# A change to a kernel

A Trainium2 kernel in raw Bass. Each change is traced through the code before it is run; then its result is given, and at the end why.

## The inputs

The reference program's inputs, by name, type and shape:

~~~text
x: float32 [512, 512]
src: int32 [8192]
dst: int32 [8192]
edge_attr_8: float32 [8192, 8]
L0_gnn_Wq: float32 [512, 512]
L0_gnn_bq: float32 [512]
L0_gnn_Wk: float32 [512, 512]
L0_gnn_bk: float32 [512]
L0_gnn_Wv: float32 [512, 512]
L0_gnn_bv: float32 [512]
L0_gnn_Wo: float32 [512, 512]
L0_gnn_bo: float32 [512]
L0_gnn_ln1_g: float32 [512]
L0_gnn_ln1_b: float32 [512]
L0_gnn_ln2_g: float32 [512]
L0_gnn_ln2_b: float32 [512]
L0_gnn_W1: float32 [512, 1024]
L0_gnn_b1: float32 [1024]
L0_gnn_W2: float32 [1024, 512]
L0_gnn_b2: float32 [512]
L1_gnn_W_l: float32 [512, 512]
L1_gnn_b_l: float32 [512]
L1_gnn_W_r: float32 [512, 512]
L1_gnn_gamma: float32 [512]
L1_gnn_beta: float32 [512]
L2_gnn_W1: float32 [512, 1024]
L2_gnn_b1: float32 [1024]
L2_gnn_W2: float32 [1024, 512]
L2_gnn_b2: float32 [512]
L3_gnn_eps: float32 []
L3_gnn_W1: float32 [512, 512]
L3_gnn_b1: float32 [512]
L3_gnn_W2: float32 [512, 512]
L3_gnn_b2: float32 [512]
L3_gnn_gamma: float32 [512]
L3_gnn_beta: float32 [512]
~~~

## The kernel

This version passes the check below. Parts that the changes do not touch are left out, as marked.

~~~python
# ... lines 1 to 3 stand in the diff
ALU = mybir.AluOpType
# ... lines 5 to 10 stand in the diff
U32 = mybir.dt.uint32
P = 128
N = 512
D = 512
F = 1024
H = 8
DH = D // H
E = 8192
NT = N // P
FT = F // P
ET = E // P
BS = 16
NB = N // BS
BT = 3
# ... lines 25 to 34 left out
TINY = 1e-37
COLS = {}
for _name, _tiles in (("bq", NT), ("bk", NT), ("ln1_g", NT), ("ln1_b", NT), ("ln2_g", NT), ("ln2_b", NT),
                      ("b1_0", FT), ("b_l", NT), ("gamma1", NT), ("beta1", NT), ("b1_2", FT), ("b1_3", NT)):
# ... lines 39 to 65 stand in the diff
        idx_src = sb("idx_src", [P, ET], I32)
        idx_dst = sb("idx_dst", [P, ET], I32)
        src_i = sb("src_i", [P, ET], I32)
        src_f = sb("src_f", [P, ET])
# ... lines 70 to 76 left out
        ident = sb("ident", [P, P])
        ident_b = sb("ident_b", [P, P], BF16)
        before = sb("before", [P, P])
        loop_i = sb("loop_i", [P, P])
# ... lines 81 to 95 left out
        gin_c = sb("gin_c", [P, 1])
# ... lines 97 to 102 left out
        dinv_c = sb("dinv_c", [P, NT])
# ... lines 104 to 115 left out
        c2 = wslot[:, 0, :, :]
# ... lines 117 to 120 left out
        rcnt_bc = wpart_f[:, 0:N]
        dinv_bc = wpart_f[:, N:2 * N]
        srec = z_sb[:, :, :].rearrange("p t n -> p (t n)")[:, GT * H:GT * (H + REC)].rearrange(
            "p (g r) -> p g r", r=REC)
        wide_b = wide[:, :, :].rearrange("p a n -> p (a n)").bitcast(BF16)
        w_ring = wide_b[:, 0:2 * BT * 3 * P].rearrange("p (s k c) -> p s k c", s=2 * BT, k=3)
        d_ring = wide_b[:, 2 * BT * 3 * P:2 * BT * (3 * P + N)].rearrange("p (s n) -> p s n", s=2 * BT)
        no_edge = wide_b[:, 0:NT * N].rearrange("p (t n) -> p t n", t=NT)
# ... lines 129 to 142 stand in the diff
        def rowp(name):
            return row_bc[:, ROWS.index(name), :]
        bank = [ctx.enter_context(nc.psum_tensor(f"bank{i}", [P, 512], F32)) for i in range(8)]
# ... lines 146 to 153 stand in the diff
            "rows_made", "tiles_made",
# ... lines 155 to 166 stand in the diff
            sp.wait_ge(S["bias_in"], 16)
            sp.dma_start(x_sb[:, :, :], k_major(x)).then_inc(S["x_in"], 16)
            sp.dma_start(wslot[:, 0, :, :], k_major(wq)).then_inc(S["wq_in"], 16)
            sp.dma_start(wslot[:, 1, :, :], k_major(wk)).then_inc(S["wk_in"], 16)
            sp.dma_start(wslot[:, 2, :, :], k_major(wv)).then_inc(S["wv_in"], 16)
            sp.dma_start(row_bc[:, 0, :], rows[0:1, :].partition_broadcast(P)).then_inc(S["bv_in"], 16)
            sp.wait_ge(S["empties"], 1)
            def clear():
                sp.dma_start(sorted_d[:, :].rearrange("(p s g) r -> p s (g r)", p=P, s=4),
                             empty.unsqueeze(1).broadcast_to([P, 4, GT * REC // 4])).then_inc(S["cleared"], 16)
            clear()
            sp.wait_ge(S["cleared"], 16)
            sp.sem_inc(S["table_ready"], 1)
            sp.dma_start(wslot[:, 3, :, :], k_major(wo)).then_inc(S["wo_in"], 16)
            sp.wait_ge(S["turned"], NT)
            sp.wait_ge(S["earlier_ready"], 1)
            rounds = sp.value_load(rounds_i[0:1, 0:1], min_val=1, max_val=E // CAP + 1)
            with nc.sync.Fori(0, rounds) as r:
                sp.wait_ge(S["round_built"], r + 1)
                sp.wait_ge(S["scattered"], 16 * ET * r + 16 * ET)
                sp.dma_start(srec.rearrange("p g r -> p (g r)"),
                             sorted_d[:, :].rearrange("(p g) r -> p (g r)", p=P)).then_inc(S["srec_in"], 16)
                sp.wait_ge(S["srec_in"], 16 * r + 16)
                clear()
                sp.wait_ge(S["cleared"], 16 * r + 32)
                sp.sem_inc(S["table_ready"], 1)
            sp.wait_ge(S["round_built"], rounds + 1)
            sp.wait_ge(S["b_ready"], rounds * NB + 2)
            for n in range(1, len(ROWS)):
# ... lines 196 to 211 stand in the diff
            sp.wait_ge(S["out_done"], 16 * NT)
        @block.gpsimd
        def _(pool):
            nc.gpsimd.memset(empty, -1.0).then_inc(S["empties"], 1)
            nc.gpsimd.iota(iota_i[:, :], [[1, N]], base=0, channel_multiplier=0).then_inc(S["pool_order"], 1)
            nc.gpsimd.memset(keep, 1.0).then_inc(S["kept"], 1)
            nc.gpsimd.memset(ident[:, :], 0.0).then_inc(S["pool_order"], 1)
            nc.gpsimd.memset(ones[:, :], 1.0).then_inc(S["pool_order"], 1)
            pool.wait_ge(S["pool_order"], 3)
            nc.gpsimd.affine_select(out=ident[:, :], in_=ident[:, :], compare_op=ALU.not_equal, fill=1.0,
                                    base=0, pattern=[[-1, P]], channel_multiplier=1).then_inc(S["consts"], 1)
            nc.gpsimd.affine_select(out=before[:, :], in_=ones[:, :], compare_op=ALU.is_gt, fill=0.0,
                                    base=0, pattern=[[1, P]], channel_multiplier=-1).then_inc(S["consts"], 1)
# ... lines 225 to 232 left out
            with nc.gpsimd.Fori(0, rounds) as r:
# ... lines 234 to 242 left out
                pool.sem_inc(S["rest_steps"], 1)
                def split(n, ins):
                    ins.then_inc(S["rest_steps"], 1)
                    pool.wait_ge(S["rest_steps"], r * 7 + 2 * n)
                    pool.sem_inc(S["rest_steps"], 1)
# ... lines 248 to 251 left out
                nc.gpsimd.tensor_tensor(wpart[:, f, 2, :], wrest[:, f, :], wpart[:, f, 1, :], ALU.subtract
                                        ).then_inc(S["rest_split"], 1)
                with nc.gpsimd.Fori(0, NB // 2) as i:
                    for u in range(2):
                        pool.wait_ge(S["b_out"], r * NB + i * 2 + (u + 3))
                        part = stage[:, u, :]
                        at = bass.ds(i * (2 * BS) + u * BS, BS)
                        nc.gpsimd.tensor_tensor(c2[:, :, at], c2[:, :, at],
                                                part[:, NT * P:].rearrange("p (t i) -> p t i", i=BS), ALU.add)
                        nc.gpsimd.tensor_tensor(big[:, :, at], big[:, :, at],
                                                part[:, 0:NT * P].rearrange("p (a i) -> p a i", i=BS), ALU.add
                                                ).then_inc(S["b_ready"], 1)
            pool.wait_ge(S["b_ready"], rounds * NB + 2)
            for h in range(H):
                for t in range(NT if h < H - 1 else NT // 2):
# ... lines 267 to 288 stand in the diff
            act.dma_start(idx_dst[:, :], dst.rearrange("(p t) -> p t", p=P)).then_inc(S["dst_in"], 16)
            act.dma_start(att_b[:, :, :], bias.rearrange("(p t) h -> p t h", p=P)).then_inc(S["bias_in"], 16)
            act.dma_start(col[:, :], cols).then_inc(S["cols_in"], 16)
            act.dma_start(gin_c[:, :], eps.rearrange("(a b) -> a b", a=1).partition_broadcast(P)
                          ).then_inc(S["eps_in"], 16)
            def ln_std(n, t):
                act.wait_ge(S["ln_var"], n * NT + t + 1)
                nc.scalar.activation(std[:, t:t + 1], mv[:, t, 1:2], ACT.Sqrt, bias=eps_c[:, 0:1]
                                     ).then_inc(S["ln_std"], 1)
            def ln_relu(n, to, done):
                for t in range(NT):
                    ln_std(n, t)
# ... lines 301 to 313 stand in the diff
            nc.scalar.activation(rec[:, :, 2:REC], att_b[:, :, :], ACT.Exp).then_inc(S["weights_exp"], 1)
            act.wait_ge(S["eps_column"], 1)
            ln_relu(0, h_sb, "h_ready")
            for t in range(NT):
                ln_std(1, t)
# ... lines 319 to 325 stand in the diff
                nc.scalar.activation(q_t[:, t, :], bank[4 + t][:, :], ACT.Identity, bias=bq8[:, t:t + 1],
                                     scale=DH ** -0.5).then_inc(S["q_ready"], 1)
            for t in range(NT):
                act.wait_ge(S["k_mm"], t + 1)
                nc.scalar.activation(k_t[:, t, :], bank[t][:, :], ACT.Identity, bias=colp("bk", t)
# ... lines 331 to 335 left out
            with nc.scalar.Fori(0, rounds) as r:
                with nc.scalar.Fori(0, NB // 2) as i:
                    for u in range(2):
# ... lines 339 to 341 left out
                        nc.scalar.copy(stage[:, u, 0:NT * P], bank[4 + u][:, :]).then_inc(S["b_out"], 1)
            def exps(h):
                for t in range(NT):
                    act.wait_ge(S["lowered"], h * NT + t + 1)
                    nc.scalar.activation(score[h % 3][:, t, :], score[h % 3][:, t, :], ACT.Exp
                                         ).then_inc(S["e_ready"], 1)
            for h in range(H):
                for t in range(NT):
                    act.wait_ge(S["st_mm"], h * NT + t + 1)
                    if h >= 3:
                        act.wait_ge(S["p_ready"], (h - 3) * NT + t + 1)
                    if h == 0:
                        act.wait_ge(S["b_ready"], rounds * NB + 2)
                    nc.scalar.copy(score[h % 3][:, t, :], bank[t][:, :]).then_inc(S["score_ready"], 1)
                if h == 0:
                    for t in range(NT):
                        act.wait_ge(S["c2_turned"], t + 1)
                        nc.scalar.copy(c1[:, t, :], bank[4 + t][:, :]).then_inc(S["c1_ready"], 1)
                if h >= 2:
                    exps(h - 2)
            exps(H - 2)
            exps(H - 1)
# ... lines 364 to 379 stand in the diff
                                     ).then_inc(S["lin1_ready"], 1)
                act.wait_ge(S["bn_var"], t + 1)
                nc.scalar.activation(std[:, t:t + 1], mv[:, t, 1:2], ACT.Sqrt, bias=eps_c[:, 0:1]
                                     ).then_inc(S["bn_std"], 1)
                act.wait_ge(S["bn_coef"], t + 1)
# ... lines 385 to 393 stand in the diff
                nc.scalar.activation(z_sb[:, t, :], bank[4 + t][:, :], ACT.Identity, scale=dinv_c[:, t:t + 1]
                                     ).then_inc(S["gcn2_ready"], 1)
# ... lines 396 to 405 stand in the diff
        @block.vector
        def _(dve):
            order = [0]
            def link(ins):
                order[0] += 1
                ins.then_inc(S["vector_order"], 1)
                dve.wait_ge(S["vector_order"], order[0])
            def mark(ins):
                order[0] += 1
# ... lines 415 to 420 stand in the diff
            def ln_coef(n, t, divided=False):
                c = slice(t, t + 1)
                dve.wait_ge(S["ln_std"], n * NT + t + 1)
                link(nc.vector.reciprocal(rstd[:, c], std[:, c]))
                if divided:
                    link(nc.vector.tensor_tensor(rstd[:, c], rstd[:, c], dinv_c[:, c], ALU.mult))
                nc.vector.scalar_tensor_tensor(out=shift[:, c], in0=mv[:, t, 0:1], scalar=-1.0, in1=rstd[:, c],
                                               op0=ALU.mult, op1=ALU.mult).then_inc(S["ln_coef"], 1)
            def ln_plain(n, t, source):
                dve.wait_ge(S["ln_coef"], n * NT + t + 1)
                nc.vector.tensor_scalar(z_sb[:, t, :], source[:, t, :], rstd[:, t:t + 1], shift[:, t:t + 1],
                                        ALU.mult, ALU.add).then_inc(S["z_ready"], 1)
# ... lines 433 to 474 left out
            def make_rows(base):
                at = [0]
# ... lines 477 to 510 left out
            half = NT * H // 2
# ... lines 512 to 565 left out
            nc.vector.tensor_reduce(deg[:, :], c2, AX.X, ALU.add).then_inc(S["deg_ready"], 1)
# ... lines 567 to 602 left out
            for n in range(H + 3):
# ... lines 604 to 609 left out
                if n == H + 1:
                    for t in range(NT // 2, NT):
                        dve.wait_ge(S["e_ready"], (H - 1) * NT + t + 1)
                        p = big[:, t * H + H - 1, :]
                        nc.vector.tensor_tensor(p, score[(H - 1) % 3][:, t, :], p, ALU.mult
                                                ).then_inc(S["last_p_ready"], 1)
                if n == H + 2:
                    dve.wait_ge(S["deg_mm"], 1)
                    nc.vector.tensor_copy(dinv_bc[:, :], bank[0][:, :]).then_inc(S["deg_ready"], 1)
# ... lines 619 to 624 left out
            settle()
            for t in range(NT):
                dve.wait_ge(S["wo_mm"], t + 1)
                link(nc.vector.tensor_tensor(h_sb[:, t, :], bank[4 + t][:, :], h_sb[:, t, :], ALU.add))
                moments(t, h_sb, "ln_var")
# ... lines 630 to 658 stand in the diff
                moments(t, z_sb, "bn_var")
                dve.wait_ge(S["bn_std"], t + 1)
                link(nc.vector.reciprocal(rstd[:, c], std[:, c]))
                link(nc.vector.tensor_tensor(rstd[:, c], rstd[:, c], colp("gamma1", t), ALU.mult))
                link(nc.vector.scalar_tensor_tensor(out=shift[:, c], in0=mv[:, t, 0:1], scalar=-1.0,
# ... lines 664 to 692 stand in the diff
                link(nc.vector.tensor_tensor(h_sb[:, t, :], bank[4 + t][:, :], rowp("b2_3"), ALU.add))
                moments(t, h_sb, "ln_var")
                dve.wait_ge(S["ln_var"], 6 * NT + t + 1)
                mark(nc.vector.scalar_tensor_tensor(out=z_sb[:, t, :], in0=h_sb[:, t, :], scalar=mv[:, t, 0:1],
                                                    in1=rowp("gamma3"), op0=ALU.subtract, op1=ALU.mult))
# ... lines 698 to 703 left out
        def _(pe):
            def tile(ap, t):
                return ap[:, t * P:(t + 1) * P]
            def turn(source, first, done):
                for c in range(NT):
                    for t in range(NT):
                        last = nc.tensor.transpose(tile(bank[first + c], t), tile(source[:, t, :], c), ident[:, :])
                    last.then_inc(S[done], 1)
            def turn_by_row(source, first, ready, base, done):
                for t in range(NT):
                    pe.wait_ge(S[ready], base + t + 1)
                    for c in range(NT):
# ... lines 716 to 729 stand in the diff
                        if ready and m == 0:
                            pe.wait_ge(S[ready], base + k + 1)
                        last = nc.tensor.matmul(bank[b][:, :], tile(a, m), r, start=(k == 0),
                                                stop=(k == len(lhs) - 1))
                    last.then_inc(S[done], 1)
            def ks(a, n=NT):
                return [a[:, k, :] for k in range(n)]
            lo, hi = (0, 1, 2, 3), (4, 5, 6, 7)
# ... lines 738 to 744 left out
            pe.wait_ge(S["wq_in"], 16)
            pe.wait_ge(S["earlier_ready"], 1)
            product(hi, ks(wslot[:, 0, :, :]), ks(t_sb), "q_mm", "t_ready")
            pe.wait_ge(S["wk_in"], 16)
            product(lo, ks(wslot[:, 1, :, :]), ks(t_sb), "k_mm")
            pe.wait_ge(S["wv_in"], 16)
# ... lines 751 to 755 left out
            with nc.tensor.Fori(0, rounds) as r:
                with nc.tensor.Fori(0, NB // 2) as i:
                    for u in range(2):
                        pe.wait_ge(S["b_out"], r * NB + i * 2 + (u + 1))
                        for q in range(BT):
                            slot = u * BT + q
                            pe.wait_ge(S["wd_ready"], r * GT + i * (2 * BT) + (slot + 1))
                            for j in range(NT):
                                to = tile(d_ring[:, slot, :], j)
# ... lines 765 to 768 left out
                                last = nc.tensor.matmul(bank[6 + u][:, j * BS:(j + 1) * BS], to, own_hot[:, bass.ds(i * (2 * BT) + slot, 1), :],
# ... lines 770 to 786 left out
            def peaks_turned(h):
# ... lines 788 to 792 left out
                for t in range(NT):
                    last = nc.tensor.transpose(tile(bank[4], t), tile(peak[:, 2 * (h % 2), :], t), ident[:, :])
# ... lines 795 to 801 left out
            def weighted(h):
# ... lines 803 to 807 left out
                for m in range(NT):
                    o = bank[6 + h % 2][:, m * (DH + 1):(m + 1) * (DH + 1)]
                    for t in range(NT):
                        last = nc.tensor.matmul(o, tile(big[:, t * H + h, :], m), v_sb[:, t, h, :],
                                                start=(t == 0), stop=(t == NT - 1))
                last.then_inc(S["pv_mm"], 1)
            for n in range(H + 3):
# ... lines 815 to 822 left out
                if n == H + 1:
                    pe.wait_ge(S["score_ready"], H * NT)
                    for k in range(NT):
                        last = nc.tensor.matmul(bank[0][:, :], ones[:, :], c1[:, k, :], start=(k == 0),
                                                stop=(k == NT - 1))
                    last.then_inc(S["deg_mm"], 1)
            pe.wait_ge(S["deg_ready"], 2)
            pe.wait_ge(S["att_ready"], H)
            turn(z_sb, 0, "turned")
# ... lines 832 to 848 stand in the diff
                    last = nc.tensor.transpose(tile(bank[4 + c], t), tile(bn_t[:, t, :], c), ident[:, :])
# ... lines 850 to 873 stand in the diff
    from concourse.bass_utils import run_bass_kernel_spmd
    def as_cols(*vectors):
        return np.ascontiguousarray(np.concatenate([np.asarray(v).reshape(-1, P) for v in vectors]).T)
# ... lines 877 to 901 left out
~~~

## The check

Each version is built for the chip and then run in the instruction-level simulator with its race detector on. The run must end, and the outputs must be finite and agree with the reference within bounds. A version can fail by a data race, a semaphore race, a deadlock, NaN or inf, wrong values, a read of memory that it has not written, or a refusal by the build. The simulator fills memory that was never written with NaN and refuses most reads of bytes that still belong to an earlier tile.

## Change 1, to the kernel above

~~~diff
--- before.py
+++ after.py
@@ -1,3 +1,4 @@
+from collections import namedtuple
 from contextlib import ExitStack
 import concourse.bass as bass
 from concourse import mybir
@@ -5,6 +6,7 @@
 ACT = mybir.ActivationFunctionType
 AX = mybir.AxisListType
 F32 = mybir.dt.float32
+F32R = mybir.dt.float32r
 BF16 = mybir.dt.bfloat16
 F16 = mybir.dt.float16
 I32 = mybir.dt.int32
@@ -39,27 +41,32 @@
     COLS[_name] = (sum(t for _, t in COLS.values()), _tiles)
 N_COLS = sum(t for _, t in COLS.values())
 ROWS = ("bv", "bo", "b2_0", "b2_2", "b2_3", "gamma3", "beta3")
+Place = namedtuple("Place", ("full", "rounded"))
 def gnn_kernel(nc, x, src, dst, bias, eps, cols, rows, wq, wk, wv, wo, w1_0, w2_0,
                wl_t, wr_t, w1_2, w2_2, w1_3t, w2_3t, out):
     ctx = ExitStack()
     with ctx:
         def sb(name, shape, dt=F32):
             return ctx.enter_context(nc.sbuf_tensor(name, shape, dt))
+        def sb_rounded(name, shape):
+            at = nc.sbuf_base
+            assert at % 32 == 0
+            return sb(name, shape), nc.alloc_sbuf_tensor_at(name + "_rounded", shape, F32R, offset=at)
         def sem(name):
             return ctx.enter_context(nc.semaphore(name))
         def k_major(w):
             return w.rearrange("(k p) n -> p k n", p=P)
         x_sb = sb("x_sb", [P, NT, D])
-        h_sb = sb("h_sb", [P, NT, D])
-        z_sb = sb("z_sb", [P, NT, D])
-        t_sb = sb("t_sb", [P, NT, N])
-        q_t = sb("q_t", [P, NT, N])
-        k_t = sb("k_t", [P, NT, N])
-        v_sb = sb("v_sb", [P, NT, H, DH + 1])
+        h_sb, h_sb_r = sb_rounded("h_sb", [P, NT, D])
+        z_sb, z_sb_r = sb_rounded("z_sb", [P, NT, D])
+        t_sb, t_sb_r = sb_rounded("t_sb", [P, NT, N])
+        q_t, q_t_r = sb_rounded("q_t", [P, NT, N])
+        k_t, k_t_r = sb_rounded("k_t", [P, NT, N])
+        v_sb, v_sb_r = sb_rounded("v_sb", [P, NT, H, DH + 1])
         c1 = sb("c1", [P, NT, N])
-        wide = sb("wide", [P, FT, N])
-        big = sb("big", [P, NT * H, N])
-        wslot = sb("wslot", [P, 4, NT, D])
+        wide, wide_r = sb_rounded("wide", [P, FT, N])
+        big, big_r = sb_rounded("big", [P, NT * H, N])
+        wslot, wslot_r = sb_rounded("wslot", [P, 4, NT, D])
         row_bc = sb("row_bc", [P, len(ROWS), D])
         col = sb("col", [P, N_COLS])
         bq8 = sb("bq8", [P, NT])
@@ -129,14 +136,24 @@
         peak = wide[:, 2:6, :]
         diag = wide[:, 6:8, :].rearrange("p s (t c) -> p s t c", t=NT)
         score = [t_sb, wslot[:, 1, :, :], wslot[:, 2, :, :]]
-        w1_0s = big[:, 0:8, :].rearrange("p (k a) n -> p k (a n)", a=2)
-        w2_0s = big[:, 8:16, :]
-        wl_s, wr_s = big[:, 16:20, :], big[:, 20:24, :]
-        w1_3s, w2_3s = big[:, 24:28, :], big[:, 28:32, :]
         bn_t = wide[:, NT:, :]
-        w1_2s = wslot[:, 0:2, :, :].rearrange("p s (k a) n -> p (s k) (a n)", a=2)
-        w2_2s = wslot[:, 2:4, :, :].rearrange("p s k n -> p (s k) n")
-        c1_loop, c2_loop = q_t, k_t
+        def both(view, full, rounded):
+            return Place(view(full), view(rounded))
+        h_at = both(lambda a: a[:, :, :], h_sb, h_sb_r)
+        z_at = both(lambda a: a[:, :, :], z_sb, z_sb_r)
+        t_at = both(lambda a: a[:, :, :], t_sb, t_sb_r)
+        spare_at = both(lambda a: a[:, :, :, :].rearrange("p t h d -> p (t h d)")[:, 0:NT * D].rearrange(
+            "p (t n) -> p t n", t=NT), v_sb, v_sb_r)
+        t_lo = both(lambda a: a[:, 3, :, :], wslot, wslot_r)
+        wide_at = both(lambda a: a[:, :, :], wide, wide_r)
+        wide_lo = both(lambda a: a[:, 1:3, :, :].rearrange("p s t n -> p (s t) n"), wslot, wslot_r)
+        c1_hi, c1_lo = both(lambda a: a[:, :, :], q_t, q_t_r), both(lambda a: a[:, :, :], k_t, k_t_r)
+        c2_hi = both(lambda a: a[:, NT:, :], wide, wide_r)
+        c2_lo = both(lambda a: a[:, 0, :, :], wslot, wslot_r)
+        def unit(n):
+            return both(lambda a: a[:, n * FT:(n + 1) * FT, :], big, big_r)
+        weights = {"w1_0": (unit(0), unit(1)), "w2_0": (unit(2), unit(3)), "w_lr": (unit(0), unit(1)),
+                   "w1_2": (unit(2), unit(3)), "w2_2": (unit(0), unit(1)), "w_3": (unit(2), unit(3))}
         def colp(name, t):
             a, _ = COLS[name]
             return col[:, a + t:a + t + 1]
@@ -146,8 +163,11 @@
         sorted_d = nc.dram_tensor("sorted_records", [GT * P, REC], F32)
         S = {name: sem(name) for name in (
             "x_in", "src_in", "dst_in", "bias_in", "cols_in", "rows_in", "eps_in",
-            "wq_in", "wk_in", "wv_in", "wo_in", "w1_0_in", "w2_0_in", "wl_in", "wr_in",
-            "w1_2_in", "w2_2_in", "w1_3_in", "w2_3_in", "srec_in", "cleared", "scattered", "out_done",
+            "wq_in", "wk_in", "wv_in", "wo_in",
+            "w1_0_in", "w1_0_hi", "w1_0_lo", "w2_0_in", "w2_0_hi", "w2_0_lo", "w_lr_in", "w_lr_hi", "w_lr_lo",
+            "w1_2_in", "w1_2_hi", "w1_2_lo", "w2_2_in", "w2_2_hi", "w2_2_lo", "w_3_in", "w_3_hi", "w_3_lo",
+            "hi_ready", "lo_ready", "mean_lo", "base_ready", "rcnt_ready", "dinv_ready", "mean_c1_ready",
+            "gcn_c1_ready", "c2_hi_ready", "mean_ready", "srec_in", "cleared", "scattered", "out_done",
             "vector_order", "scalar_order", "pool_order",
             "consts", "kept", "eps_column", "bias_col", "empties", "ln_var", "ln_std", "ln_coef", "h_ready", "z_ready",
             "edge_sums", "edge_bases", "bias_top", "bias_top_all", "bias_low", "rec_ready", "weights_exp",
@@ -155,12 +175,18 @@
             "turned", "t_ready", "q_mm", "q_ready", "k_mm", "k_ready", "v_mm", "v_ready",
             "c1_ready", "no_edge_ready", "bv_in", "earlier_ready", "index_steps", "split_steps", "round_built", "table_ready", "scatter_open", "b_out", "row_moved",
             "peak_steps", "peaks", "peak_mm", "diag_steps", "diag_ready", "floor_mm", "lowered", "wd_ready", "wd_used", "b_mm", "b_ready",
-            "st_mm", "score_ready", "e_ready", "p_ready", "last_p_ready", "rest_steps", "rest_split", "pv_mm", "att_ready", "bigfree", "wslotfree",
+            "st_mm", "score_ready", "e_ready", "p_ready", "last_p_ready", "rest_steps", "rest_split", "pv_mm", "att_ready",
             "wo_mm", "x1h_ready", "ff1_mm", "ff1_ready", "ff2_mm",
-            "deg_mm", "deg_std", "deg_ready", "c1i_ready", "loop_steps", "c2_turned", "c2_ready", "h_base",
+            "deg_mm", "deg_std", "deg_ready", "loop_steps", "c2_turned", "c2_ready", "h_base",
             "agg1_mm", "agg1_ready", "lin1_mm", "lin1_ready", "bn_var", "bn_std", "bn_coef", "bn_ready",
             "back_mm", "y_ready", "agg2_mm", "agg2_ready", "gcn1_mm", "gcn1_ready", "gcn2_mm", "gcn2_ready",
             "agg2b_mm", "agg3_mm", "agg3_ready", "gin1_mm", "gin1_ready", "gin2_mm", "out_ready")}
+        parts_at = {}
+        for name, tiles in (("ff_in", NT), ("ff_mid", FT), ("h1", NT), ("mean", NT), ("h1_t", NT), ("y", NT),
+                            ("gcn_in", NT), ("gcn_mid", FT), ("gcn_out", NT), ("h3", NT), ("gin_in", NT),
+                            ("gin_mid", NT)):
+            parts_at[name] = parts_at.get("end", 0)
+            parts_at["end"] = parts_at[name] + tiles
         block = ctx.enter_context(nc.Block())
         @block.sync
         def _(sp):
@@ -196,16 +222,25 @@
                 sp.dma_start(row_bc[:, n, :], rows[n:n + 1, :].partition_broadcast(P)
                              ).then_inc(S["rows_in"], 16)
             sp.wait_ge(S["pv_mm"], H)
-            sp.dma_start(w1_0s, k_major(w1_0)).then_inc(S["w1_0_in"], 16)
-            sp.dma_start(w2_0s, k_major(w2_0)).then_inc(S["w2_0_in"], 16)
-            sp.dma_start(wl_s, k_major(wl_t)).then_inc(S["wl_in"], 16)
-            sp.dma_start(wr_s, k_major(wr_t)).then_inc(S["wr_in"], 16)
-            sp.dma_start(w1_3s, k_major(w1_3t)).then_inc(S["w1_3_in"], 16)
-            sp.dma_start(w2_3s, k_major(w2_3t)).then_inc(S["w2_3_in"], 16)
-            sp.wait_ge(S["c2_ready"], NT)
-            sp.dma_start(w1_2s, k_major(w1_2)).then_inc(S["w1_2_in"], 16)
-            sp.wait_ge(S["wo_mm"], NT)
-            sp.dma_start(w2_2s, k_major(w2_2)).then_inc(S["w2_2_in"], 16)
+            def load(name, matrix, half=None):
+                to = weights[name][0].full
+                if half is not None:
+                    to = to[:, half * NT:(half + 1) * NT, :]
+                elif matrix.shape[1] == F:
+                    to = to.rearrange("p (k a) n -> p k (a n)", a=2)
+                sp.dma_start(to, k_major(matrix)).then_inc(S[name + "_in"], 16)
+            load("w1_0", w1_0)
+            load("w2_0", w2_0)
+            sp.wait_ge(S["ff1_mm"], FT)
+            load("w_lr", wl_t, 0)
+            load("w_lr", wr_t, 1)
+            sp.wait_ge(S["ff2_mm"], NT)
+            load("w1_2", w1_2)
+            sp.wait_ge(S["lin1_mm"], NT)
+            load("w2_2", w2_2)
+            sp.wait_ge(S["gcn1_mm"], FT)
+            load("w_3", w1_3t, 0)
+            load("w_3", w2_3t, 1)
             for t in range(NT):
                 sp.wait_ge(S["out_ready"], t + 1)
                 sp.dma_start(out[t * P:(t + 1) * P, :], z_sb[:, t, :]).then_inc(S["out_done"], 16)
@@ -267,22 +302,61 @@
                     pool.wait_ge(S["e_ready"], h * NT + t + 1)
                     p = big[:, t * H + h, :]
                     nc.gpsimd.tensor_tensor(p, score[h % 3][:, t, :], p, ALU.mult).then_inc(S["p_ready"], 1)
+            order = [0]
+            def link(ins):
+                order[0] += 1
+                ins.then_inc(S["loop_steps"], 1)
+                pool.wait_ge(S["loop_steps"], order[0])
+            def weight_lo(name, loaded=16):
+                lo, hi = weights[name]
+                for q in range(4):
+                    part = slice(q * FT // 4, (q + 1) * FT // 4)
+                    pool.wait_ge(S[name + "_hi"], q + 1)
+                    nc.gpsimd.tensor_tensor(lo.rounded[:, part, :], lo.full[:, part, :], hi.rounded[:, part, :].bitcast(F32),
+                                            ALU.subtract).then_inc(S[name + "_lo"], 1)
+            def c1_parts(row, done):
+                for t in range(NT):
+                    link(nc.gpsimd.tensor_tensor(c1_lo.full[:, t, :], c1[:, t, :], row[:, :], ALU.mult))
+                    link(nc.gpsimd.tensor_scalar(c1_hi.rounded[:, t, :], c1_lo.full[:, t, :], 1.0, None, ALU.mult))
+                    nc.gpsimd.tensor_tensor(c1_lo.rounded[:, t, :], c1_lo.full[:, t, :], c1_hi.rounded[:, t, :].bitcast(F32),
+                                            ALU.subtract).then_inc(S[done], 1)
             pool.wait_ge(S["eps_in"], 16)
-            nc.gpsimd.tensor_scalar(gin_c[:, :], gin_c[:, :], 1.0, None, ALU.add).then_inc(S["loop_steps"], 1)
+            link(nc.gpsimd.tensor_scalar(gin_c[:, :], gin_c[:, :], 1.0, None, ALU.add))
+            link(nc.gpsimd.tensor_scalar(loop_i[:, :], ident[:, :], gin_c[:, 0:1], None, ALU.mult))
+            pool.wait_ge(S["c1_ready"], NT)
+            for t in range(NT):
+                d = slice(t * P, (t + 1) * P)
+                nc.gpsimd.tensor_tensor(c2[:, t, d], c2[:, t, d], loop_i[:, :], ALU.add
+                                        ).then_inc(S["c2_ready"], 1)
+            weight_lo("w1_0")
+            pool.wait_ge(S["z_ready"], 2 * NT)
+            for t in range(NT):
+                link(nc.gpsimd.tensor_tensor(h_sb[:, t, :], h_sb[:, t, :], rowp("b2_0"), ALU.add))
+                nc.gpsimd.tensor_tensor(h_sb[:, t, :], h_sb[:, t, :], x_sb[:, t, :], ALU.add
+                                        ).then_inc(S["base_ready"], 1)
+            weight_lo("w2_0")
             pool.wait_ge(S["st_mm"], H * NT)
-            pool.wait_ge(S["loop_steps"], 1)
-            nc.gpsimd.tensor_scalar(loop_i[:, :], ident[:, :], gin_c[:, 0:1], None, ALU.mult
-                                    ).then_inc(S["loop_steps"], 1)
-            nc.gpsimd.tensor_copy(c2_loop[:, :, :], c2).then_inc(S["loop_steps"], 1)
-            pool.wait_ge(S["c1_ready"], NT)
-            nc.gpsimd.tensor_copy(c1_loop[:, :, :], c1[:, :, :]).then_inc(S["loop_steps"], 1)
-            pool.wait_ge(S["loop_steps"], 4)
+            pool.wait_ge(S["rcnt_ready"], 1)
+            c1_parts(rcnt_bc, "mean_c1_ready")
+            weight_lo("w_lr")
+            for t in range(NT):
+                pool.wait_ge(S["hi_ready"], parts_at["mean"] + t + 1)
+                nc.gpsimd.tensor_tensor(wide_lo.rounded[:, t, :], wide_lo.full[:, t, :],
+                                        wide_at.rounded[:, t, :].bitcast(F32),
+                                        ALU.subtract).then_inc(S["mean_lo"], 1)
+            pool.wait_ge(S["agg1_mm"], NT)
             for t in range(NT):
                 d = slice(t * P, (t + 1) * P)
-                nc.gpsimd.tensor_tensor(c2_loop[:, t, d], c2_loop[:, t, d], loop_i[:, :], ALU.add
+                link(nc.gpsimd.tensor_tensor(c1[:, t, d], c1[:, t, d], ident[:, :], ALU.add))
+            pool.wait_ge(S["dinv_ready"], 2)
+            c1_parts(dinv_bc, "gcn_c1_ready")
+            weight_lo("w1_2")
+            weight_lo("w2_2")
+            weight_lo("w_3")
+            pool.wait_ge(S["c2_hi_ready"], NT)
+            for t in range(NT):
+                nc.gpsimd.tensor_tensor(c2_lo.rounded[:, t, :], c2[:, t, :], c2_hi.rounded[:, t, :].bitcast(F32), ALU.subtract
                                         ).then_inc(S["c2_ready"], 1)
-                nc.gpsimd.tensor_tensor(c1_loop[:, t, d], c1_loop[:, t, d], ident[:, :], ALU.add
-                                        ).then_inc(S["c1i_ready"], 1)
         @block.scalar
         def _(act):
             act.dma_start(idx_src[:, :], src.rearrange("(p t) -> p t", p=P)).then_inc(S["src_in"], 16)
@@ -301,13 +375,17 @@
                     act.wait_ge(S["ln_coef"], n * NT + t + 1)
                     nc.scalar.activation(to[:, t, :], x_sb[:, t, :], ACT.Relu, bias=shift[:, t:t + 1],
                                          scale=rstd[:, t:t + 1]).then_inc(S[done], 1)
-            def to_t(done, banks, gain=None, offset=None):
+            def weight_hi(name, q):
+                part = slice(q * FT // 4, (q + 1) * FT // 4)
+                lo, hi = weights[name]
+                nc.scalar.copy(hi.rounded[:, part, :], lo.full[:, part, :]).then_inc(S[name + "_hi"], 1)
+            def to_t(done, banks, to=t_sb, gain=None, offset=None):
                 for t in range(NT):
                     act.wait_ge(S["turned"], done + t + 1)
                     kw = {}
                     if gain:
                         kw = dict(bias=colp(offset, t), scale=colp(gain, t))
-                    nc.scalar.activation(t_sb[:, t, :], bank[banks + t][:, :], ACT.Identity, **kw
+                    nc.scalar.activation(to[:, t, :], bank[banks + t][:, :], ACT.Identity, **kw
                                          ).then_inc(S["t_ready"], 1)
             act.wait_ge(S["bias_low"], 1)
             act.wait_ge(S["empties"], 1)
@@ -319,7 +397,7 @@
             act.wait_ge(S["cols_in"], 16)
             nc.scalar.mul(bq8[:, :], col[:, COLS["bq"][0]:COLS["bq"][0] + NT], DH ** -0.5
                           ).then_inc(S["scalar_order"], 1)
-            to_t(0, 0, "ln1_g", "ln1_b")
+            to_t(0, 0, t_sb, "ln1_g", "ln1_b")
             act.wait_ge(S["scalar_order"], 1)
             for t in range(NT):
                 act.wait_ge(S["q_mm"], t + 1)
@@ -364,16 +442,28 @@
             to_t(NT, 0)
             for t in range(NT):
                 ln_std(2, t)
+                if t == 0:
+                    act.wait_ge(S["w1_0_in"], 16)
+                    weight_hi("w1_0", 0)
+                if t < NT - 1:
+                    weight_hi("w1_0", t + 1)
             nc.scalar.activation(dinv_c[:, :], deg[:, :], ACT.Sqrt, bias=1.0).then_inc(S["deg_std"], 1)
-            to_t(2 * NT, 0, "ln2_g", "ln2_b")
+            to_t(2 * NT, 0, t_lo.full, "ln2_g", "ln2_b")
             act.wait_ge(S["deg_ready"], 3)
             nc.scalar.activation(dinv_bc[:, :], dinv_bc[:, :], ACT.Sqrt, bias=1.0).then_inc(S["deg_std"], 1)
             for f in range(FT):
                 act.wait_ge(S["ff1_mm"], f + 1)
-                nc.scalar.activation(wide[:, f, :], bank[(4 + f) % 8][:, :], ACT.Silu, bias=colp("b1_0", f)
+                nc.scalar.activation(wide_lo.full[:, f, :], bank[(4 + f) % 8][:, :], ACT.Silu, bias=colp("b1_0", f)
                                      ).then_inc(S["ff1_ready"], 1)
+                if f == 0:
+                    act.wait_ge(S["w2_0_in"], 16)
+                if f < 4:
+                    weight_hi("w2_0", f)
             ln_relu(3, h_sb, "h_ready")
-            to_t(3 * NT, 4)
+            for t in range(NT):
+                act.wait_ge(S["agg1_mm"], t + 1)
+                nc.scalar.copy(wide_lo.full[:, t, :], bank[t][:, :]).then_inc(S["mean_ready"], 1)
+            to_t(3 * NT, 4, t_lo.full)
             for t in range(NT):
                 act.wait_ge(S["lin1_mm"], t + 1)
                 nc.scalar.activation(z_sb[:, t, :], bank[t][:, :], ACT.Identity, bias=colp("b_l", t)
@@ -385,9 +475,12 @@
                 nc.scalar.activation(bn_t[:, t, :], z_sb[:, t, :], ACT.Relu, bias=shift[:, t:t + 1],
                                      scale=rstd[:, t:t + 1]).then_inc(S["bn_ready"], 1)
             ln_relu(4, z_sb, "y_ready")
+            for t in range(NT):
+                act.wait_ge(S["agg2_mm"], t + 1)
+                nc.scalar.copy(t_lo.full[:, t, :], bank[t][:, :]).then_inc(S["agg2_ready"], 1)
             for f in range(FT):
                 act.wait_ge(S["gcn1_mm"], f + 1)
-                nc.scalar.activation(wide[:, f, :], bank[(4 + f) % 8][:, :], ACT.Relu, bias=colp("b1_2", f)
+                nc.scalar.activation(wide_lo.full[:, f, :], bank[(4 + f) % 8][:, :], ACT.Relu, bias=colp("b1_2", f)
                                      ).then_inc(S["gcn1_ready"], 1)
             for t in range(NT):
                 act.wait_ge(S["gcn2_mm"], t + 1)
@@ -396,10 +489,10 @@
             ln_relu(5, h_sb, "h_ready")
             for t in range(NT):
                 act.wait_ge(S["agg3_mm"], t + 1)
-                nc.scalar.copy(t_sb[:, t, :], bank[4 + t][:, :]).then_inc(S["agg3_ready"], 1)
+                nc.scalar.copy(z_sb[:, t, :], bank[4 + t][:, :]).then_inc(S["agg3_ready"], 1)
             for t in range(NT):
                 act.wait_ge(S["gin1_mm"], t + 1)
-                nc.scalar.activation(wide[:, t, :], bank[t][:, :], ACT.Relu, bias=colp("b1_3", t)
+                nc.scalar.activation(wide_lo.full[:, t, :], bank[t][:, :], ACT.Relu, bias=colp("b1_3", t)
                                      ).then_inc(S["gin1_ready"], 1)
             for t in range(NT):
                 ln_std(6, t)
@@ -415,6 +508,23 @@
                 ins.then_inc(S["vector_order"], 1)
             def settle():
                 dve.wait_ge(S["vector_order"], order[0])
+            split_tiles = [0]
+            def split_hi(name, t, whole, hi):
+                assert split_tiles[0] == parts_at[name] + t
+                split_tiles[0] += 1
+                nc.vector.tensor_copy(hi.rounded[:, t, :], whole.full[:, t, :]).then_inc(S["hi_ready"], 1)
+            def split_lo(name, t, whole, hi, lo=None):
+                dve.wait_ge(S["hi_ready"], parts_at[name] + t + 1)
+                to = whole if lo is None else lo
+                nc.vector.tensor_tensor(to.rounded[:, t, :], whole.full[:, t, :], hi.rounded[:, t, :].bitcast(F32), ALU.subtract
+                                        ).then_inc(S["lo_ready"], 1)
+            def weight_hi(name, loaded=16):
+                lo, hi = weights[name]
+                dve.wait_ge(S[name + "_in"], loaded)
+                for q in range(4):
+                    part = slice(q * FT // 4, (q + 1) * FT // 4)
+                    nc.vector.tensor_copy(hi.rounded[:, part, :], lo.full[:, part, :]
+                                          ).then_inc(S[name + "_hi"], 1)
             def moments(t, source, done):
                 link(nc.vector.bn_stats(stats[:, t, :], source[:, t, :]))
                 nc.vector.bn_aggr(mv[:, t, :], stats[:, t, :]).then_inc(S[done], 1)
@@ -630,29 +740,42 @@
                 ln_coef(2, t)
                 ln_plain(2, t, h_sb)
             for t in range(NT):
-                link(nc.vector.tensor_tensor(h_sb[:, t, :], h_sb[:, t, :], rowp("b2_0"), ALU.add))
-                mark(nc.vector.tensor_tensor(h_sb[:, t, :], h_sb[:, t, :], x_sb[:, t, :], ALU.add))
+                dve.wait_ge(S["t_ready"], 2 * NT + t + 1)
+                split_hi("ff_in", t, t_lo, t_at)
+                split_lo("ff_in", t, t_lo, t_at)
             dve.wait_ge(S["deg_ready"], 2)
             nc.vector.tensor_single_scalar(rcnt_bc[:, :], dinv_bc[:, :], 1.0, ALU.max).then_inc(S["deg_ready"], 1)
             dve.wait_ge(S["deg_ready"], 3)
-            link(nc.vector.reciprocal(rcnt_bc[:, :], rcnt_bc[:, :]))
+            nc.vector.reciprocal(rcnt_bc[:, :], rcnt_bc[:, :]).then_inc(S["rcnt_ready"], 1)
+            for f in range(FT):
+                dve.wait_ge(S["ff1_ready"], f + 1)
+                split_hi("ff_mid", f, wide_lo, wide_at)
+                split_lo("ff_mid", f, wide_lo, wide_at)
             dve.wait_ge(S["deg_std"], 2)
-            mark(nc.vector.reciprocal(dinv_bc[:, :], dinv_bc[:, :]))
-            mark(nc.vector.reciprocal(dinv_c[:, :], dinv_c[:, :]))
-            settle()
-            for t in range(NT):
+            nc.vector.reciprocal(dinv_bc[:, :], dinv_bc[:, :]).then_inc(S["dinv_ready"], 1)
+            nc.vector.reciprocal(dinv_c[:, :], dinv_c[:, :]).then_inc(S["dinv_ready"], 1)
+            for t in range(NT):
+                dve.wait_ge(S["base_ready"], t + 1)
                 dve.wait_ge(S["ff2_mm"], t + 1)
                 link(nc.vector.tensor_tensor(x_sb[:, t, :], bank[4 + t][:, :], h_sb[:, t, :], ALU.add))
                 moments(t, x_sb, "ln_var")
                 ln_coef(3, t)
-            for t in range(NT):
-                dve.wait_ge(S["agg1_mm"], t + 1)
-                nc.vector.tensor_tensor(wide[:, t, :], bank[t][:, :], rcnt_bc[:, :], ALU.mult
-                                        ).then_inc(S["agg1_ready"], 1)
-            dve.wait_ge(S["h_ready"], 2 * NT)
+                dve.wait_ge(S["h_ready"], NT + t + 1)
+                split_hi("h1", t, h_at, z_at)
+                split_lo("h1", t, h_at, z_at, spare_at)
+                if t == NT - 2:
+                    weight_hi("w_lr", 32)
+            for t in range(NT):
+                dve.wait_ge(S["mean_ready"], t + 1)
+                split_hi("mean", t, wide_lo, wide_at)
+            for t in range(NT):
+                dve.wait_ge(S["t_ready"], 3 * NT + t + 1)
+                split_hi("h1_t", t, t_lo, t_at)
+                split_lo("h1_t", t, t_lo, t_at)
             for t in range(NT):
                 mark(nc.vector.tensor_tensor(x_sb[:, t, :], x_sb[:, t, :], h_sb[:, t, :], ALU.add))
             settle()
+            weight_hi("w1_2")
             for t in range(NT):
                 c = slice(t, t + 1)
                 dve.wait_ge(S["lin1_ready"], t + 1)
@@ -664,29 +787,56 @@
                                                     in1=rstd[:, c], op0=ALU.mult, op1=ALU.mult))
                 nc.vector.tensor_tensor(shift[:, c], shift[:, c], colp("beta1", t), ALU.add
                                         ).then_inc(S["bn_coef"], 1)
-            for t in range(NT + 1):
+            for t in range(NT + 2):
                 if t < NT:
                     dve.wait_ge(S["back_mm"], t + 1)
                     link(nc.vector.tensor_tensor(x_sb[:, t, :], bank[4 + t][:, :], x_sb[:, t, :], ALU.add))
                     moments(t, x_sb, "ln_var")
-                if t >= 1:
+                if 1 <= t < NT + 1:
                     ln_coef(4, t - 1, divided=True)
-            for t in range(NT):
-                dve.wait_ge(S["agg2_mm"], t + 1)
-                nc.vector.tensor_tensor(t_sb[:, t, :], bank[t][:, :], dinv_bc[:, :], ALU.mult
-                                        ).then_inc(S["agg2_ready"], 1)
+                if t >= 2:
+                    dve.wait_ge(S["y_ready"], t - 1)
+                    split_hi("y", t - 2, z_at, spare_at)
+                    split_lo("y", t - 2, z_at, spare_at)
+            for t in range(NT):
+                dve.wait_ge(S["agg2_ready"], t + 1)
+                split_hi("gcn_in", t, t_lo, t_at)
+                split_lo("gcn_in", t, t_lo, t_at)
+            weight_hi("w2_2")
+            for f in range(FT):
+                dve.wait_ge(S["gcn1_ready"], f + 1)
+                split_hi("gcn_mid", f, wide_lo, wide_at)
+                split_lo("gcn_mid", f, wide_lo, wide_at)
+            weight_hi("w_3", 32)
+            for t in range(NT):
+                dve.wait_ge(S["gcn2_ready"], t + 1)
+                split_hi("gcn_out", t, z_at, spare_at)
+                split_lo("gcn_out", t, z_at, spare_at)
+            dve.wait_ge(S["c2_ready"], NT)
+            for t in range(NT):
+                nc.vector.tensor_copy(c2_hi.rounded[:, t, :], c2[:, t, :]).then_inc(S["c2_hi_ready"], 1)
             for t in range(NT):
                 dve.wait_ge(S["agg2b_mm"], t + 1)
-                link(nc.vector.scalar_tensor_tensor(out=h_sb[:, t, :], in0=bank[t][:, :], scalar=dinv_c[:, t:t + 1],
-                                                    in1=rowp("b2_2"), op0=ALU.mult, op1=ALU.add))
+                link(nc.vector.tensor_tensor(h_sb[:, t, :], bank[t][:, :], rowp("b2_2"), ALU.add))
                 link(nc.vector.scalar_tensor_tensor(out=x_sb[:, t, :], in0=h_sb[:, t, :], scalar=0.0,
                                                     in1=x_sb[:, t, :], op0=ALU.max, op1=ALU.add))
                 moments(t, x_sb, "ln_var")
                 ln_coef(5, t)
+                dve.wait_ge(S["h_ready"], 2 * NT + t + 1)
+                split_hi("h3", t, h_at, t_at)
+                split_lo("h3", t, h_at, t_at)
             dve.wait_ge(S["h_ready"], 3 * NT)
             for t in range(NT):
                 mark(nc.vector.tensor_tensor(x_sb[:, t, :], x_sb[:, t, :], rowp("beta3"), ALU.add))
             settle()
+            for t in range(NT):
+                dve.wait_ge(S["agg3_ready"], t + 1)
+                split_hi("gin_in", t, z_at, spare_at)
+                split_lo("gin_in", t, z_at, spare_at)
+            for t in range(NT):
+                dve.wait_ge(S["gin1_ready"], t + 1)
+                split_hi("gin_mid", t, wide_lo, wide_at)
+                split_lo("gin_mid", t, wide_lo, wide_at)
             for t in range(NT):
                 c = slice(t, t + 1)
                 dve.wait_ge(S["gin2_mm"], t + 1)
@@ -716,14 +866,46 @@
                         last = nc.tensor.transpose(tile(bank[first + c], t), tile(source[:, t, :], c), ident[:, :])
                         if t == NT - 1:
                             last.then_inc(S[done], 1)
-            def product_by_row(banks, lhs, rhs, ready, base, done):
+            def halves(hi, lo, n=NT):
+                return [(hi.rounded[:, k, :], lo.rounded[:, k, :]) for k in range(n)]
+            def reads(name, n=NT):
+                at = parts_at[name]
+                if name == "mean":
+                    return [(at + k + 1, "mean_lo", k + 1) for k in range(n)]
+                lows = at - NT if at > parts_at["mean"] else at
+                return [(at + k + 1, "lo_ready", lows + k + 1) for k in range(n)]
+            def product_by_row(banks, lhs, rhs, ready, done):
                 for k, (a, r) in enumerate(zip(lhs, rhs)):
-                    pe.wait_ge(S[ready], base + k + 1)
+                    pe.wait_ge(S["hi_ready"], ready[k][0])
                     for m, b in enumerate(banks):
-                        last = nc.tensor.matmul(bank[b][:, :], tile(a, m), r, start=(k == 0),
+                        nc.tensor.matmul(bank[b][:, :], tile(a[0], m), r[0], start=(k == 0), stop=False)
+                    pe.wait_ge(S[ready[k][1]], ready[k][2])
+                    for m, b in enumerate(banks):
+                        nc.tensor.matmul(bank[b][:, :], tile(a[0], m), r[1], start=False, stop=False)
+                        last = nc.tensor.matmul(bank[b][:, :], tile(a[1], m), r[0], start=False,
                                                 stop=(k == len(lhs) - 1))
                         if k == len(lhs) - 1:
                             last.then_inc(S[done], 1)
+            def product_in_parts(banks, lhs, rhs, ready, done):
+                for m, b in enumerate(banks):
+                    for k, (a, r) in enumerate(zip(lhs, rhs)):
+                        if ready and m == 0:
+                            pe.wait_ge(S["hi_ready"], ready[k][0])
+                        nc.tensor.matmul(bank[b][:, :], tile(a[0], m), r[0], start=(k == 0), stop=False)
+                    for k, (a, r) in enumerate(zip(lhs, rhs)):
+                        if ready and m == 0:
+                            pe.wait_ge(S[ready[k][1]], ready[k][2])
+                        nc.tensor.matmul(bank[b][:, :], tile(a[0], m), r[1], start=False, stop=False)
+                        last = nc.tensor.matmul(bank[b][:, :], tile(a[1], m), r[0], start=False,
+                                                stop=(k == len(lhs) - 1))
+                    last.then_inc(S[done], 1)
+            def weight(name, n=FT):
+                pe.wait_ge(S[name + "_hi"], 4)
+                pe.wait_ge(S[name + "_lo"], 4)
+                lo, hi = weights[name]
+                if n == NT:
+                    lo, hi = (Place(*(v.rearrange("p (k a) n -> p k (a n)", a=2) for v in a)) for a in (lo, hi))
+                return halves(hi, lo, n)
             def product(banks, lhs, rhs, done, ready=None, base=0):
                 for m, b in enumerate(banks):
                     for k, (a, r) in enumerate(zip(lhs, rhs)):
@@ -832,17 +1014,13 @@
             pe.wait_ge(S["wo_in"], 16)
             product(hi, ks(t_sb), ks(wslot[:, 3, :, :]), "wo_mm", "t_ready", NT)
             turn_by_row(z_sb, 0, "z_ready", NT, "turned")
-            pe.wait_ge(S["w1_0_in"], 16)
-            product(hi + lo, ks(w1_0s), ks(t_sb), "ff1_mm", "t_ready", 2 * NT)
-            pe.wait_ge(S["w2_0_in"], 16)
-            product(hi, ks(wide, FT), ks(w2_0s, FT), "ff2_mm", "ff1_ready")
-            product_by_row(lo, ks(h_sb), ks(c1), "h_ready", NT, "agg1_mm")
+            product_in_parts(hi + lo, weight("w1_0", NT), halves(t_at, t_lo), reads("ff_in"), "ff1_mm")
+            product_in_parts(hi, halves(wide_at, wide_lo, FT), weight("w2_0"), reads("ff_mid", FT), "ff2_mm")
+            pe.wait_ge(S["mean_c1_ready"], NT)
+            product_by_row(lo, halves(z_at, spare_at), halves(c1_hi, c1_lo), reads("h1"), "agg1_mm")
             pe.wait_ge(S["ln_coef"], 4 * NT)
             turn(h_sb, 4, "turned")
-            pe.wait_ge(S["agg1_ready"], NT)
-            pe.wait_ge(S["t_ready"], 4 * NT)
-            pe.wait_ge(S["wl_in"], 16)
-            pe.wait_ge(S["wr_in"], 16)
+            w_lr = weight("w_lr")
             def back(t):
                 pe.wait_ge(S["bn_ready"], t + 1)
                 for c in range(NT):
@@ -850,24 +1028,25 @@
                     if t == NT - 1:
                         last.then_inc(S["back_mm"], 1)
             for m in range(NT):
-                product([m], [a[:, m * P:(m + 1) * P] for a in ks(wl_s) + ks(wr_s)], ks(wide) + ks(t_sb), "lin1_mm")
+                if m == 0:
+                    pe.wait_ge(S["mean_ready"], NT)
+                product_in_parts([m], [(tile(a, m), tile(b, m)) for a, b in w_lr],
+                                 halves(wide_at, wide_lo) + halves(t_at, t_lo),
+                                 reads("mean") + reads("h1_t") if m == 0 else None, "lin1_mm")
                 if m >= 1:
                     back(m - 1)
             back(NT - 1)
-            pe.wait_ge(S["c1i_ready"], NT)
-            product_by_row(lo, ks(z_sb), ks(c1_loop), "y_ready", 0, "agg2_mm")
-            pe.wait_ge(S["w1_2_in"], 16)
-            pe.wait_ge(S["agg2_ready"], NT)
-            product(hi + lo, ks(w1_2s), ks(t_sb), "gcn1_mm")
-            pe.wait_ge(S["w2_2_in"], 16)
-            product(hi, ks(wide, FT), ks(w2_2s, FT), "gcn2_mm", "gcn1_ready")
-            product(lo, ks(c1_loop), ks(z_sb), "agg2b_mm", "gcn2_ready")
-            pe.wait_ge(S["c2_ready"], NT)
-            product_by_row(hi, ks(h_sb), ks(c2_loop), "h_ready", 2 * NT, "agg3_mm")
-            pe.wait_ge(S["w1_3_in"], 16)
-            product(lo, ks(w1_3s), ks(t_sb), "gin1_mm", "agg3_ready")
-            pe.wait_ge(S["w2_3_in"], 16)
-            product(hi, ks(wide), ks(w2_3s), "gin2_mm", "gin1_ready")
+            pe.wait_ge(S["gcn_c1_ready"], NT)
+            product_by_row(lo, halves(spare_at, z_at), halves(c1_hi, c1_lo), reads("y"), "agg2_mm")
+            product_in_parts(hi + lo, weight("w1_2", NT), halves(t_at, t_lo), reads("gcn_in"), "gcn1_mm")
+            product_in_parts(hi, halves(wide_at, wide_lo, FT), weight("w2_2"), reads("gcn_mid", FT), "gcn2_mm")
+            product_in_parts(lo, halves(c1_hi, c1_lo), halves(spare_at, z_at), reads("gcn_out"), "agg2b_mm")
+            pe.wait_ge(S["c2_hi_ready"], NT)
+            pe.wait_ge(S["c2_ready"], 2 * NT)
+            product_by_row(hi, halves(t_at, h_at), halves(c2_hi, c2_lo), reads("h3"), "agg3_mm")
+            w_3 = weight("w_3")
+            product_in_parts(lo, w_3[:NT], halves(spare_at, z_at), reads("gin_in"), "gin1_mm")
+            product_in_parts(hi, halves(wide_at, wide_lo), w_3[NT:], reads("gin_mid"), "gin2_mm")
 def kernel(**inputs):
     import numpy as np
     import concourse.bacc as bacc
~~~

### Trace

1. The diff in order.
- Imports `namedtuple`, adds `F32R` and `Place`.
- `sb_rounded` gives `h_sb`, `z_sb`, `t_sb`, `q_t`, `k_t`, `v_sb`, `wide`, `big` and `wslot` a float32r alias at the same offset.
- Views: the old weight views go. `t_lo` is `wslot[3]`, `wide_lo` is `wslot[1:3]`, `c1_hi`/`c1_lo` are `q_t`/`k_t`, `c2_hi` is `wide[4:8]`, `c2_lo` is `wslot[0]`, `spare_at` is the front of `v_sb`; `big` becomes four 8-tile units.
- Semaphores are renamed and added; `parts_at` numbers the split tiles.
- SP loads weights in stages.
- Pool forms weight lows, scaled `c1`, the residual base and `c2`.
- ACT makes two weight highs and copies aggregates out of PSUM.
- DVE splits activations and makes four weight highs.
- PE runs three products for each old one.

2. Do the aliases cover the same bytes? `at = nc.sbuf_base` is read before `sb(name, shape)` runs, in a statement of its own ahead of the return tuple. Both have 4-byte elements and one shape. `spare_at` needs 4*512 = 2048 elements, and `v_sb` has 4*8*65 = 2080. The alias takes no second space by its form `alloc_sbuf_tensor_at`; how the builder books it is not printed.

3. Split counters. `parts_at`: ff_in 0, ff_mid 4, h1 12, mean 16, h1_t 20, y 24, gcn_in 28, gcn_mid 32, gcn_out 40, h3 44, gin_in 48, gin_mid 52. DVE issues in that order, and the assert in `split_hi` checks it. `mean` has no DVE low, so `lows = at - NT if at > parts_at["mean"]` must subtract 4: h1 waits `lo_ready` 13..16, h1_t 17..20, gin_mid's last 52. DVE issues 4+8+4 lows before mean and 4+4+4+8+4+4+4+4 after, total 52. Exact.

4. Weight units. w1_0 loads unit 0 with high in unit 1, w2_0 units 2/3. `load("w_lr", ...)` waits `ff1_mm` FT, after which nothing reads units 0/1; w1_2 waits `ff2_mm`, w2_2 waits `lin1_mm`, w_3 waits `gcn1_mm`. Highs are written only after the load. ACT's w1_0 highs: t=0 writes q 0 and 1, t=1 writes 2, t=2 writes 3, t=3 none; four increments. Pool waits `S[name + "_hi"], q + 1` before subtracting in place, so the reader of the full value is done. `weight` waits 4 and 4 and returns `halves(hi, lo, n)`, the right way round.

5. Could this staging deadlock? Pool order: w1_0 lows, `base_ready`, w2_0 lows, mean `c1`, w_lr lows, mean lows, GCN `c1`, w1_2, w2_2, w_3, `c2`. The w2_0 highs come from ACT at f=0..3 after `ff1_mm`, which needs only w1_0 and ff_in. DVE's ff2 loop waits `base_ready`, issued by Pool earlier. At t=2 DVE waits `w_lr_in` 32, needing only `ff1_mm`. agg1 needs `mean_c1_ready`, from `rcnt_ready`, which DVE gives before ff_mid. lin1 needs w_lr lows and mean lows, both before Pool's `agg1_mm` wait, already met. w_3's DVE wait needs `gcn1_mm`, and gcn1 needs only w1_2 and gcn_in. No cycle.

6. The y pipeline runs six trips. t=0 takes moments 0; t=2 takes moments 2, `ln_coef(4, 1)` and y 0 at `y_ready` 1; t=5 splits y 3 at `y_ready` 4. ACT's `ln_relu(4, ...)` needs only `ln_coef` 16+t+1, issued one trip before. h3 waits `h_ready` 8+t+1 after `ln_coef(5, t)`, and ACT does each row separately. Both move.

7. PSUM reuse. ff1 fills banks 4..7 then 0..3; ACT empties `(4 + f) % 8`. ff2's first matmul in bank 4 waits `hi_ready` 5, hence `ff1_ready` 1; bank 5 follows all eight waits. agg1 uses 0..3, emptied by ff1_ready 8. lin1 waits `mean_ready` NT first. agg2 waits y, after the lin1 evacuation; gcn1 waits gcn_in, hence `agg2_ready` 4. agg2b enters 0..3 after `gcn1_ready` 8, agg3 enters 4..7 after `gcn2_ready` 4, gin1 follows h3 (after DVE read 0..3), gin2 follows `agg3_ready`. Each group starts with `start=(k == 0)` per bank, and no bank holds two open groups; by the Trainium skill's PSUM page two groups open at once in one bank × quadrant cannot both start that way.

8. SBUF reuse of the low buffers. `t_lo` overwrites `wo`: ACT waits `turned` 9, a transpose PE issues after the `wo` product, and the TensorE page states matmuls complete in program order. `z_at` receives h1 highs after `t_ready` 12, so the transposes reading `z_sb` are done. `spare_at` gets h1 lows when `weighted` is long complete. ACT's `z_sb` writes after lin1_mm follow agg1; after gcn2_mm they follow agg2; after agg3_mm they follow agg2b. `c2_hi` sits on `wide[4:8]`, where gcn_mid highs lived: DVE has waited `gcn2_ready` 4 by then. `bn_t` shares it earlier, with gcn_mid behind `gcn1_mm`, after the `back` transposes.

9. Pool's in-place writes. Does the `c2` diagonal add overtake a reader? `c1_ready` NT follows `c2_turned`, so the transposes are done. DVE's `tensor_reduce(deg[:, :], c2, ...)` precedes its loop, whose `lowered` feeds `e_ready`, which Pool has waited for. Other readers in the omitted loop cannot be seen. `h_sb` base adds wait `z_ready` 2*NT, after `ln_plain(2, t, h_sb)`. `rowp("b2_0")` has no Pool wait on `rows_in`; the old DVE read it at this place with no printed wait after the omitted part, so the wait stands earlier on DVE and reaches Pool through `z_ready`. `c1_parts` overwrites `q_t`/`k_t` after `st_mm` H*NT, and the second time after `agg1_mm` NT.

10. `dinv_c` lost its `settle()`. ACT's scale read is ordered through `dinv_ready` 2, `gcn_c1_ready` and PE. DVE reads it in `ln_coef(4, ..., divided=True)` without waiting `dinv_ready`. The Trainium skill warns that a same-engine read after write needs a semaphore or an intervening op. Here dozens of `link` waits on later DVE instructions lie between, and the VectorE queue is strict FIFO, so completion of a later one implies the reciprocal is done. Closed by `dve.wait_ge(S["vector_order"], order[0])`.

11. Mathematics. hi*hi + hi*lo + lo*hi leaves only lo*lo out. Mean scaling moves from DVE to columns of `c1`, which are destinations. In agg2b `c1` is stationary, so its columns are output rows and the `dinv` factor is inside; the removed `scalar=dinv_c` matches, while the source factor stays in ACT's `scale=dinv_c[:, t:t + 1]`.

12. Legality. Every new matmul takes `.rounded` on both sides, written through the rounded name by copy, multiply by 1.0 or subtract. Pool touches only SBUF. Whether Pool may write float32r, the Trainium skill does not say; nothing printed forbids it. Semaphores grow by roughly twenty, out of the 256 on the core, of which some are reserved.

13. Weighing: no read, bank or count was found unordered. The riskiest new access is Pool's in-place `c2`/`c1` work, closed by Pool's `e_ready` waits, `pool.wait_ge(S["c1_ready"], NT)` and `pool.wait_ge(S["agg1_mm"], NT)`; the residue is builder treatment of float32r aliases and the `dinv_c` read. The forecast is that the version should pass.

Verdict before the run: it passes the check (chance of passing: 75 in 100).

### Result

The version passed the check.

## Why change 1 passed

A near version read memory that it had not written, or went out of bounds:

~~~text
RuntimeError: Attempt to read data for sbuf tensor big (id: 22) accessed memory that's potentially conflicting with
  - big_rounded_56 (line 54, 
~~~

From that version to this one (the hunks that bear on the fault; 5 others are left out):

~~~diff
--- before.py
+++ after.py
@@ -313,5 +313,5 @@
                     part = slice(q * FT // 4, (q + 1) * FT // 4)
                     pool.wait_ge(S[name + "_hi"], q + 1)
-                    nc.gpsimd.tensor_tensor(lo.rounded[:, part, :], lo.full[:, part, :], hi.full[:, part, :],
+                    nc.gpsimd.tensor_tensor(lo.rounded[:, part, :], lo.full[:, part, :], hi.rounded[:, part, :].bitcast(F32),
                                             ALU.subtract).then_inc(S[name + "_lo"], 1)
             def c1_parts(row, done):
@@ -516,5 +517,5 @@
                 dve.wait_ge(S["hi_ready"], parts_at[name] + t + 1)
                 to = whole if lo is None else lo
-                nc.vector.tensor_tensor(to.rounded[:, t, :], whole.full[:, t, :], hi.full[:, t, :], ALU.subtract
+                nc.vector.tensor_tensor(to.rounded[:, t, :], whole.full[:, t, :], hi.rounded[:, t, :].bitcast(F32), ALU.subtract
                                         ).then_inc(S["lo_ready"], 1)
             def weight_hi(name, loaded=16):
~~~

The easiest break was the read-back of a split's high half. Two tensors lie on the same bytes: `sb(name, shape)` and the alias `name + "_rounded"`. The high half of each weight is written under the alias: for `w1_0` and `w2_0` by ACT's `nc.scalar.copy(hi.rounded[:, part, :], lo.full[:, part, :])`, for the other four by DVE's `nc.vector.tensor_copy` with the same operands. Pool must then subtract it as float32. This version reads it as `hi.rounded[:, part, :].bitcast(F32)`, so the read keeps the name under which the bytes were written.

The near version read `hi.full[:, part, :]` there. Its message says a read for "sbuf tensor big" met memory "potentially conflicting with" `big_rounded_56`. Only weights sit in `big` among the new splits, so the refused read is likely Pool's in `weight_lo`; the message does not name the instruction. The semaphore wait `S[name + "_hi"], q + 1` stood there too, so order was not what failed. The message and the cure point to this rule: the simulator refuses most reads, under one tensor name, of bytes last written under an overlapping one. DVE's `split_lo` has the same cure.

Reads under the full name stay sound because a full-name write comes first: `load` refills the low unit, and h1's low half goes to `spare_at`, leaving `h_sb` intact for `turn(h_sb, 4, "turned")`.

On a chip. No chip run of this version is shown, and a pass in the simulator leaves that open.

The trace in hindsight. The forecast was right. Steps 3, 4 and 7 carried it: the tile numbers, 52 low splits, four increments per weight high and the bank reuse all recount. Step 12 came nearest the cause, noting that operands are written through the rounded name, but it checked matmul operands only and never asked under which name the subtractions read the high half. Step 13 named Pool's `c2`/`c1` work as riskiest and left "builder treatment of float32r aliases" open; the pass settles that doubt for the build and the simulator. Step 2 left the booking of the alias open, and steps 9 and 12 rested in part on left-out lines or on silence about Pool writing float32r.

To carry over. Where a change lays a second tensor name over the same bytes, list for each read the name of the last write to them, and check that the read uses that name, with a bitcast if the dtype differs.
